# A change to a kernel

A Trainium2 kernel in Tile. Each change is traced through the code before it is run; then its result is given, and at the end why.

## The inputs

From the reference program:

~~~python
kernel_name = 'mk_adaln_attn_ffn_d2_seqx_r8_71c9fd'
~~~

The reference program's inputs, by name, type and shape:

~~~text
x: float32 [64, 32, 512]
itok_B_78_3631: int32 [64]
itok_B_0_4: int32 [64]
itok_B_6_15: int32 [64]
itok_B_0_7: int32 [64]
L0_cond_log_dt: float32 [32]
L0_cond_C: float32 [32, 64, 2]
L0_cond_log_A_real: float32 [32, 64]
L0_cond_A_imag: float32 [32, 64]
L0_cond_D: float32 [32]
L0_attn_wq: float32 [512, 6144]
L0_attn_wkv: float32 [512, 8256]
L0_attn_wo: float32 [4096, 512]
L0_cond2_weight: float32 [512, 512]
L0_cond2_bias: float32 [512]
L0_cond2_lora_A: float32 [5, 512, 32]
L0_cond2_lora_B: float32 [512, 32]
L0_ffn_w_gate: float32 [8, 170, 64]
L0_ffn_w_up: float32 [8, 170, 64]
L0_ffn_w_down: float32 [8, 64, 170]
L1_cond_base_weight: float32 [512, 512]
L1_cond_base_bias: float32 [512]
L1_cond_lora_A_w: float32 [32, 16, 512]
L1_cond_lora_B_w: float32 [32, 512, 16]
L1_attn_bv_q: float32 [4, 128]
L1_attn_bv_k: float32 [4, 128]
L1_attn_bv_v: float32 [4, 128]
L1_cond2_W: float32 [512, 512]
L1_cond2_Wr: float32 [8, 512]
L1_cond2_A: float32 [8, 16, 512]
L1_cond2_B: float32 [8, 512, 16]
L1_ffn_W_base: float32 [512, 512]
L1_ffn_b_base: float32 [512]
L1_ffn_W_router: float32 [8, 512]
L1_ffn_b_router: float32 [8]
L1_ffn_lora_A: float32 [8, 512, 16]
L1_ffn_lora_B: float32 [8, 16, 512]
~~~

## The kernel

This version passes the check below. Parts that the changes do not touch are left out, as marked.

~~~python
import math
from contextlib import ExitStack
import concourse.bass as bass
import concourse.tile as tile
from concourse import bass_isa, mybir
from concourse._compat import with_exitstack
F32 = mybir.dt.float32
F32R = mybir.dt.float32r
F16 = mybir.dt.float16
I32 = mybir.dt.int32
AF = mybir.ActivationFunctionType
ALU = mybir.AluOpType
AX = mybir.AxisListType
PSUM = bass.MemoryType.PSUM
P = 128
NB, S, D = 64, 32, 512
NT = NB * S
NC4 = D // P
MAGIC = 12582912.0
NEG = -3.0e38
def v(ap):
    return ap.bitcast(F32)
def const_array():
    import numpy as np
    p = np.arange(P)
    f = {}
    f["phase"] = np.where(p < 64, 0.25, 0.0)[:, None]
    f["halfpi"] = np.full((P, 1), math.pi / 2)
    f["par16"] = ((p[:, None] // 16) % 2 == np.arange(2)[None]) * 1.0
    f["b16sq"] = (p[:, None] // 16 == p[None] // 16) * 1.0
    f["sigma"] = np.where(p < 64, 1.0, -1.0)[:, None]
    f["blk16"] = (p[:, None] // 16 == np.arange(8)[None]) * 1.0
    f["iota32"] = np.tile(np.arange(32.0)[None], (P, 1))
    f["lidx"] = np.arange(4)[None] * 128.0 + p[:, None]
    f["grp32"] = (p // 32)[:, None] * 1.0
    f["mod16"] = (p % 16)[:, None] * 1.0
    f["causal"] = np.where(np.arange(32)[None] <= (p % 32)[:, None], 0.0, NEG)
    f["causT"] = ((p[:, None] // 32 == p[None] // 32) & (p[:, None] <= p[None])) * 1.0
    f["bd32"] = (p[:, None] // 32 == np.arange(4)[None]) * 1.0
    f["ident"] = np.eye(P)
    f["iota8"] = np.tile(np.arange(8.0)[None], (P, 1))
    f["iota1"] = np.tile(np.arange(1.0, 9.0)[None], (P, 1))
    f["tri8"] = np.tile((np.arange(8)[None] < np.arange(8)[:, None]).reshape(1, 64) * 1.0, (P, 1))
    off, cols = {}, []
    n = 0
    for k, a in f.items():
        off[k] = (n, n + a.shape[1])
        n += a.shape[1]
        cols.append(a.astype(np.float32))
    return np.ascontiguousarray(np.concatenate(cols, 1)), off
CST, COFF = const_array()
class Ctx:
    def __init__(self, ctx, tc, a):
        self.ctx, self.tc, self.nc, self.a = ctx, tc, tc.nc, a
        pool = ctx.enter_context(tc.tile_pool(name="cst", bufs=1))
        self.cpool = pool
        self.cst = pool.tile([P, CST.shape[1]], F32, name="cst")
        self.small = pool.tile([P, 32], F32, name="small")
    def c(self, name):
        lo, hi = COFF[name]
        return self.cst[:, lo:hi]
def exp_parts(nc, pool, x, n, tag):
    k = pool.tile([P, n], F32, tag=tag + "k", name=tag + "k")
    r = pool.tile([P, n], F32, tag=tag + "r", name=tag + "r")
    q = pool.tile([P, n], F32, tag=tag + "q", name=tag + "q")
    si = pool.tile([P, n], I32, tag=tag + "s", name=tag + "s")
    V = nc.vector
    V.tensor_scalar(k, x, 1.0 / math.log(2.0), MAGIC, ALU.mult, ALU.add)
    V.tensor_scalar(k, k, MAGIC, -126.0, ALU.subtract, ALU.max)
    V.scalar_tensor_tensor(r, k, -0.693145751953125, x, ALU.mult, ALU.add)
    V.scalar_tensor_tensor(r, k, -1.42860682030941723212e-6, r, ALU.mult, ALU.add)
    V.tensor_scalar(q, r, 1.0 / 5040, None, ALU.mult)
    for c in (1.0 / 720, 1.0 / 120, 1.0 / 24, 1.0 / 6, 0.5, 1.0):
        V.scalar_tensor_tensor(q, q, c, r, ALU.add, ALU.mult)
    V.tensor_scalar(si, k, 127.0, 8388608.0, ALU.add, ALU.mult)
    return q, si.bitcast(F32)
# ... lines 77 to 79 left out
def pow2_scale(nc, pool, m, top, tag):
    V = nc.vector
    e = pool.tile([P, 1], F32, tag=tag + "e", name=tag + "e")
    s = pool.tile([P, 1], F32, tag=tag + "sc", name=tag + "sc")
    i = pool.tile([P, 1], F32, tag=tag + "iv", name=tag + "iv")
    V.tensor_scalar(e, m, 1e-30, None, ALU.max)
    V.tensor_scalar(e.bitcast(I32), e.bitcast(I32), 0x7F800000, None, ALU.bitwise_and)
    V.tensor_scalar(i, e, 2.0 ** -top, None, ALU.mult)
    V.reciprocal(s, i)
    return s, i
S2PI = 6.283184
MAG2 = 12582912.0
def phase_conv(K, xT, hs, hinv, scratch, fscr, attn_start):
    nc, tc, a = K.nc, K.tc, K.a
    V, A, G = nc.vector, nc.scalar, nc.gpsimd
    with ExitStack() as ctx:
        up = ctx.enter_context(tc.tile_pool(name="up", bufs=1, side="right"))
        uhi = up.tile([P, NC4, S, NB], F16, name="uhi")
        ulo = up.tile([P, NC4, S, NB], F16, name="ulo")
        sm = ctx.enter_context(tc.tile_pool(name="ssm", bufs=1, side="right"))
        tctx = ctx.enter_context(ExitStack())
        fp = tctx.enter_context(tc.tile_pool(name="fold", bufs=1, side="right"))
        tr = tctx.enter_context(tc.tile_pool(name="trig", bufs=1, side="right"))
        kp = tctx.enter_context(tc.tile_pool(name="kp", bufs=1, space=PSUM))
        fps = tctx.enter_context(tc.tile_pool(name="fps", bufs=2, space=PSUM))
        st = sm.tile([P, 168], F32, name="st")
        nc.sync.dma_start(out=st, in_=a["ssm"])
        nc.sync.dma_start(out=K.cst, in_=a["cst"])
        li = sm.tile([P, NB], I32, name="li")
        nc.scalar.dma_start(out=li, in_=a["len"].partition_broadcast(P))
        w2n = fp.tile([P, NC4, D], F32, name="w2n")
        w3t = fp.tile([P, NC4, D], F32, name="w3t")
        a3 = fp.tile([P, NC4, 136], F32, name="a3")
        b2t = fp.tile([P, NC4, P], F32, name="b2t")
        us = []
        for c in range(NC4):
            nc.sync.dma_start(out=xT[:, c], in_=a["xr"][c])
            us.append(xT[:, c])
        for t, nm in ((w2n, "l1w2"), (w3t, "l1w3"), (a3, "ar3"), (b2t, "l1b2t")):
            nc.sync.dma_start(out=t, in_=a[nm])
        nc.sync.dma_start(out=K.small, in_=a["small"])
        ai = st[:, 64:96]
        X, Y = st[:, 96:128], st[:, 128:160]
        def t32(name, n=32):
            return sm.tile([P, n], F32, name=name)
        q, s = exp_parts(nc, sm, st[:, 0:64], 64, "e1")
        ex = t32("ex", 64)
        V.scalar_tensor_tensor(ex, q, 1.0, s, ALU.add, ALU.mult)
        dt, ar = ex[:, 0:32], ex[:, 32:64]
        dre, dim = t32("dre"), t32("dim")
        V.tensor_tensor(dim, ai, dt, ALU.mult)
        V.scalar_tensor_tensor(dre, ar, -1.0, dt, ALU.mult, ALU.mult)
        th = sm.tile([P, 2, 32], F32, name="th")
        kk = sm.tile([P, 2, 32], F32, name="kk")
        V.tensor_copy(th[:, 0], dim)
        V.tensor_scalar(th[:, 1], dim, 32.0, None, ALU.mult)
        V.tensor_scalar(kk, th, 1.0 / (2.0 * math.pi), MAGIC, ALU.mult, ALU.add)
        V.tensor_scalar(kk, kk, MAGIC, None, ALU.subtract)
        for c in (TP1, TP2, TP3):
            V.scalar_tensor_tensor(th, kk, -c, th, ALU.mult, ALU.add)
        V.tensor_scalar(th, th, 1.0 / (2.0 * math.pi), None, ALU.mult)
        io = K.c("iota32")
        def outer(eng, dst, col, n):
            eng.tensor_tensor(
                dst, col.unsqueeze(2).to_broadcast([P, 32, n]),
                io[:, 0:n].unsqueeze(1).to_broadcast([P, 32, n]), ALU.mult)
        mE = tr.tile([P, 32, 32], F32, name="mE")
        mU = tr.tile([P, 32, 16], F32, name="mU")
        d32 = t32("d32")
        V.tensor_scalar(d32, dre, 32.0, None, ALU.mult)
        outer(G, mU, d32, 16)
        outer(G, mE, dre, 32)
        fE = tr.tile([P, 32, 32], F32, name="fE")
        kE = tr.tile([P, 32, 32], F32, name="kE")
        fU = tr.tile([P, 32, 16], F32, name="fU")
        kU = tr.tile([P, 32, 16], F32, name="kU")
        aU = tr.tile([P, 32, 16], F32, name="aU")
        outer(V, fE, th[:, 0], 32)
        V.tensor_scalar(kE, fE, K.c("phase"), MAGIC, ALU.add, ALU.add)
        V.tensor_scalar(kE, kE, MAGIC, None, ALU.subtract)
        V.scalar_tensor_tensor(fE, fE, K.c("phase"), kE, ALU.add, ALU.subtract)
        outer(V, fU, th[:, 1], 16)
        V.tensor_scalar(kU, fU, MAGIC, None, ALU.add)
        V.tensor_scalar(kU, kU, MAGIC, None, ALU.subtract)
        V.tensor_tensor(fU, fU, kU, ALU.subtract)
        sn, sh = t32("sn"), t32("sh")
        A.activation(sn, th[:, 0], AF.Sin, scale=S2PI)
        A.activation(sh, th[:, 0], AF.Sin, scale=S2PI / 2)
        A.activation(fE, fE, AF.Sin, scale=S2PI)
        A.activation(aU, fU, AF.Abs)
        A.activation(fU, fU, AF.Sin, scale=S2PI)
        A.activation(aU, aU, AF.Sin, scale=-S2PI, bias=K.c("halfpi"))
        A.activation(mE, mE, AF.Exp)
        A.activation(mU, mU, AF.Exp)
        q2, s2 = exp_parts(nc, sm, dre, 32, "e2")
        em, er, ei, t0, t1 = t32("em"), t32("er"), t32("ei"), t32("t0"), t32("t1")
        V.tensor_tensor(em, q2, s2, ALU.mult)
        V.scalar_tensor_tensor(em, s2, -1.0, em, ALU.add, ALU.add)
        V.scalar_tensor_tensor(ei, em, 1.0, sn, ALU.add, ALU.mult)
        V.scalar_tensor_tensor(t0, sh, -2.0, sh, ALU.mult, ALU.mult)
        V.scalar_tensor_tensor(er, t0, 1.0, em, ALU.add, ALU.mult)
        V.tensor_tensor(er, er, t0, ALU.add)
        den, gr, gi, xs = t32("den"), t32("gr"), t32("gi"), t32("xs")
        V.tensor_tensor(den, ar, ar, ALU.mult)
        V.tensor_tensor(t1, ai, ai, ALU.mult)
        V.tensor_tensor(den, den, t1, ALU.add)
        V.reciprocal(den, den)
        V.tensor_scalar(xs, X, K.c("sigma"), None, ALU.mult)
        V.tensor_tensor(gr, ei, ai, ALU.mult)
        V.tensor_tensor(t0, er, ar, ALU.mult)
        V.tensor_tensor(gr, gr, t0, ALU.subtract)
        V.tensor_tensor(gr, gr, den, ALU.mult)
        V.tensor_tensor(gi, ei, ar, ALU.mult)
        V.tensor_tensor(t0, er, ai, ALU.mult)
        V.scalar_tensor_tensor(gi, gi, -1.0, t0, ALU.mult, ALU.subtract)
        V.tensor_tensor(gi, gi, den, ALU.mult)
        cr, ci = t32("cr"), t32("ci")
        V.tensor_tensor(cr, xs, gr, ALU.mult)
        V.tensor_tensor(t0, Y, gi, ALU.mult)
        V.tensor_tensor(cr, cr, t0, ALU.subtract)
        V.tensor_scalar(cr, cr, 2.0, None, ALU.mult)
        V.tensor_tensor(ci, xs, gi, ALU.mult)
# ... lines 202 to 207 left out
        V.tensor_tensor(aU, aU, cr.unsqueeze(2).to_broadcast(b16), ALU.mult)
        V.tensor_tensor(fU, fU, aU, ALU.add)
        V.tensor_tensor(fU, fU, mU, ALU.mult)
        ps = kp.tile([P, 4, 8, 32], F32, name="kps")
        for g in range(4):
            nc.tensor.matmul(
                ps[:, g].rearrange("p h b -> p (h b)"), fU[:, 8 * g:8 * g + 8].rearrange("p h a -> p (h a)"),
                fE[:, 8 * g:8 * g + 8].rearrange("p h b -> p (h b)"), start=True, stop=True)
        kt = tr.tile([P, 4, 2, 32], F32, name="kt")
        ksb = t32("ksb", 128).rearrange("p (g b) -> p g b", g=4)
        for b in range(4):
            r = slice(32 * b, 32 * b + 32)
            V.tensor_tensor(kt[r], ps[r, :, 2 * b:2 * b + 2],
                            K.c("par16")[r].unsqueeze(1).unsqueeze(3).to_broadcast([32, 4, 2, 32]), ALU.mult)
        V.tensor_tensor(ksb, kt[:, :, 0], kt[:, :, 1], ALU.add)
        V.tensor_tensor(ksb[:, :, 0], ksb[:, :, 0], st[:, 160:164], ALU.add)
        mx = sm.tile([P, 12], F32, name="mx")
        ma = sm.tile([P, 3], F32, name="ma")
        V.tensor_reduce(mx[:, 4:5], ksb, AX.XY, ALU.max, apply_absolute_value=True)
        for c in range(NC4):
            V.tensor_reduce(mx[:, c:c + 1], us[c], AX.X, ALU.max, apply_absolute_value=True)
        V.tensor_reduce(mx[:, 5:6], mx[:, 0:4], AX.X, ALU.max)
        G.partition_all_reduce(ma[:, 1:2], mx[:, 5:6], channels=P, reduce_op=bass_isa.ReduceOp.max)
        usc, ui = pow2_scale(nc, sm, ma[:, 1:2], 13, "us")
        G.partition_all_reduce(ma[:, 0:1], mx[:, 4:5], channels=P, reduce_op=bass_isa.ReduceOp.max)
        ks, ki = pow2_scale(nc, sm, ma[:, 0:1], 13, "ks")
        khl = sm.tile([P, 2, 4, 32], F16, name="khl")
        V.tensor_scalar(khl[:, 0], ksb, ks, None, ALU.mult)
        V.scalar_tensor_tensor(khl[:, 1], ksb, ks, khl[:, 0], ALU.mult, ALU.subtract)
        zz = sm.tile([32, P], F16, name="zz")
        G.memset(zz, 0.0)
        for w in range(2):
            nc.sync.dma_start(out=scratch[w, :, 0:128], in_=zz)
        for h in range(8):
            (nc.sync if h % 2 else nc.scalar).dma_start(
                out=bass.AP(
                    tensor=scratch.tensor, offset=h * 640 + 128,
                    ap=[[32, 16], [20480, 2], [5120, 4], [1, 32]]),
                in_=khl[16 * h:16 * h + 16])
        kab = sm.tile([P, 4], F32, name="kab")
        V.tensor_reduce(kab, ksb, AX.X, ALU.add, apply_absolute_value=True)
        pk = fps.tile([P, D], F32, tag="fps", name="pk")
        nc.tensor.matmul(pk[:, 0:4], K.c("b16sq"), kab, start=True, stop=True)
        V.tensor_reduce(mx[:, 6:7], pk[:, 0:4], AX.X, ALU.max)
        V.tensor_scalar(mx[:, 6:7], mx[:, 6:7], ks, None, ALU.mult)
        G.partition_all_reduce(ma[:, 2:3], mx[:, 6:7], channels=P, reduce_op=bass_isa.ReduceOp.max)
        csc, cinv = pow2_scale(nc, sm, ma[:, 2:3], -1, "cs")
        V.tensor_scalar(hinv, ki, ui, cinv, ALU.mult, ALU.mult)
        msk = sm.tile([P, NC4, NB], F32, name="msk")
        mf = sm.tile([P, NB], F32, name="mf")
        V.tensor_copy(mf, li)
        for c in range(NC4):
            V.tensor_scalar(msk[:, c], mf, K.c("lidx")[:, c:c + 1], None, ALU.is_gt)
        for c in range(NC4):
            u3 = us[c].rearrange("p (s b) -> p s b", s=S)
            A.activation(uhi[:, c], u3, AF.Identity, scale=usc)
            V.scalar_tensor_tensor(ulo[:, c], u3, usc, uhi[:, c], ALU.mult, ALU.subtract)
        def fold(lhs, rhs, n, dst, name):
            p_ = fps.tile([P, D], F32, tag="fps", name="fp" + name)
            for m in range(NC4):
                nc.tensor.matmul(p_[:, :n], lhs(m), rhs[:, m], start=m == 0, stop=m == NC4 - 1)
            o_ = fp.tile([P, D], F32, tag="fo", name="fo" + name, bufs=2)
            A.activation(o_[:, :n], p_[:, :n], AF.Copy)
            nc.sync.dma_start(out=dst, in_=o_[:, :n])
        for d in range(NC4):
            fold(lambda m: w2n[:, m, d * P:d * P + P], w3t, D, fscr[d], f"w{d}")
            fold(lambda m: w2n[:, m, d * P:d * P + P], a3, 136, fscr[5 + d][:, 0:136], f"a{d}")
        fold(lambda m: b2t[:, m], w3t, D, fscr[4], "b")
        fold(lambda m: b2t[:, m], a3, 136, fscr[9][:, 0:136], "g")
        tctx.close()
        first = attn_start()
        tp = ctx.enter_context(tc.tile_pool(name="tp", bufs=4, side="right", reuse_waits="tile"))
        hp = ctx.enter_context(tc.tile_pool(name="hp", bufs=3, side="right", reuse_waits="tile"))
        cp = ctx.enter_context(tc.tile_pool(name="cp", bufs=4, space=PSUM, reuse_waits="tile"))
        pss = {}
        for g in range(8):
            T = tp.tile([P, 2, 4, D], F16, tag="T", name=f"T{g}")
            for w in range(2):
                nc.sync.dma_start(out=T[:, w], in_=bass.AP(
                    tensor=scratch.tensor, offset=w * 20480 + 4 * g * 640 + 1,
                    ap=[[1, P], [640, 4], [1, D]]))
            for c in range(NC4):
                if g % 2 == 0:
                    pss[c] = cp.tile([P, 8, NB], F32, tag="cps", name=f"cps{g}_{c}")
                ps = pss[c]
                for h in range(4):
                    ho = 4 * (g % 2) + h
                    for j in range(c + 1):
                        dl = (c - j) * P
                        for i, (wt, wu) in enumerate(((0, uhi), (0, ulo), (1, uhi))):
                            nc.tensor.matmul(
                                ps[:, ho], T[:, wt, h, dl:dl + P], wu[:, j, 4 * g + h],
                                start=(j == 0 and i == 0), stop=(j == c and i == 2))
                if g % 2 == 1:
                    g8 = 8 * (g // 2)
                    t = hp.tile([P, 8, NB], F32, tag="ht", name=f"ht{g}_{c}")
                    V.scalar_tensor_tensor(
                        t, ps, csc, msk[:, c].unsqueeze(1).to_broadcast([P, 8, NB]), ALU.mult, ALU.mult)
                    hi, lo = (hs[:, w, c].rearrange("p (b s) -> p s b", s=S)[:, g8:g8 + 8] for w in range(2))
                    A.activation(hi, t, AF.Copy)
                    V.tensor_tensor(lo, t, hi, ALU.subtract)
        for c in range(NC4):
            nc.sync.dma_start(out=xT[:, c], in_=a["xt"][:, c])
    return first
class Attn:
    def __init__(self, K, ctx):
        tc = K.tc
        self.K = K
        self.wr = ctx.enter_context(tc.tile_pool(name="wraw", bufs=4))
        self.wp = ctx.enter_context(tc.tile_pool(name="wsp", bufs=2))
        self.sm = ctx.enter_context(tc.tile_pool(name="wsm", bufs=2))
    def weights(self, pair, hinv):
        K = self.K
        nc, a = K.nc, K.a
        V, A, G = nc.vector, nc.scalar, nc.gpsimd
        wr, wp, sm = self.wr, self.wp, self.sm
        raw = []
        mx = sm.tile([P, 4], F32, tag="mx", name=f"mx{pair}")
        for m in range(4):
            t = wr.tile([P, 1024], F32, tag="raw", name=f"raw{pair}_{m}")
            nc.sync.dma_start(out=t, in_=a["wall"][pair, m])
            V.tensor_reduce(mx[:, m:m + 1], t, AX.X, ALU.max, apply_absolute_value=True)
            raw.append(t)
        ma = sm.tile([P, 4], F32, tag="ma", name=f"ma{pair}")
        G.partition_all_reduce(ma, mx, channels=P, reduce_op=bass_isa.ReduceOp.max)
        s = sm.tile([P, 4], F32, tag="s", name=f"s{pair}")
        iv = sm.tile([P, 4], F32, tag="iv", name=f"iv{pair}")
        V.tensor_scalar(s, ma, 1e-30, None, ALU.max)
        V.tensor_scalar(s.bitcast(I32), s.bitcast(I32), 0x7F800000, None, ALU.bitwise_and)
        V.tensor_scalar(iv, s, 2.0 ** -13, None, ALU.mult)
        V.reciprocal(s, iv)
        sc = sm.tile([P, 2], F32, tag="sc", name=f"sc{pair}")
        ws = []
        for m in range(4):
            t = wp.tile([P, 2, 1024], F16, tag=f"w{m}", name=f"w{pair}_{m}")
            A.activation(t[:, 0], raw[m], AF.Identity, scale=s[:, m:m + 1])
            V.scalar_tensor_tensor(t[:, 1], raw[m], s[:, m:m + 1], t[:, 0], ALU.mult, ALU.subtract)
            ws.append(t)
        V.tensor_scalar(iv[:, 0:3], iv[:, 0:3], hinv, 2.0 ** 22, ALU.mult, ALU.mult)
        V.scalar_tensor_tensor(sc[:, 0:1], iv[:, 0:1], 192.0 ** -0.5, iv[:, 1:2], ALU.mult, ALU.mult)
        V.tensor_scalar(sc[:, 0:1], sc[:, 0:1], 1e-30, None, ALU.max)
        V.tensor_tensor(sc[:, 1:2], iv[:, 2:3], iv[:, 3:4], ALU.mult)
        return ws, sc
def phase_attn(K, at_, first, hs, hinv, xT, tasks, after_tasks):
    nc, tc, a = K.nc, K.tc, K.a
    V, A, G, PE = nc.vector, nc.scalar, nc.gpsimd, nc.tensor
    TG = 512
    NG = NT // TG
    with ExitStack() as ctx:
        pr = ctx.enter_context(tc.tile_pool(name="qkv", bufs=2, reuse_waits="tile"))
        sp = ctx.enter_context(tc.tile_pool(name="soft", bufs=2, reuse_waits="tile"))
        bdp = ctx.enter_context(tc.tile_pool(name="bdp", bufs=1, reuse_waits="tile"))
        pj = ctx.enter_context(tc.tile_pool(name="pj", bufs=3, space=PSUM, reuse_waits="tile"))
        ps_s = ctx.enter_context(tc.tile_pool(name="ps_s", bufs=1, space=PSUM, reuse_waits="tile"))
        pv = ctx.enter_context(tc.tile_pool(name="pv", bufs=1, space=PSUM, reuse_waits="tile"))
        po = ctx.enter_context(tc.tile_pool(name="po", bufs=2, space=PSUM, reuse_waits="tile"))
        NBD = 2
        bds = []
        for i in range(NBD):
            t = bdp.tile([P, 2, 8, P], F16, name=f"bd{i}")
            G.memset(t, 0.0)
            bds.append(t)
        C22 = 2.0 ** -22
        weights = lambda pair: at_.weights(pair, hinv)
        K.apsum = lambda name: po.tile([P, TG], F32, tag="po", name=name)
        PAIRS = ((0, 0), (0, 1), (1, 0))
        def split(dst_hi, dst_lo, ps, scale):
            A.activation(dst_hi, ps, AF.Copy, scale=scale)
            V.scalar_tensor_tensor(dst_lo, ps, scale, dst_hi, ALU.mult, ALU.subtract)
        def proj_qk(st):
            n, g = st["n"], st["g"]
            tsl = slice(g * TG, (g + 1) * TG)
            qk = []
            for m, w in ((0, st["w"][0]), (1, st["w"][1])):
                t = pr.tile([P, 2, 2, TG], F16, tag=f"qk{m}", name=f"qk{m}_{n}")
                for h in range(2):
                    ps = pj.tile([P, TG], F32, tag="pj", name=f"pj{m}{h}_{n}")
# ... lines 385 to 390 left out
                    split(t[:, 0, h], t[:, 1, h], ps, C22)
                qk.append(t)
            st["qk"] = qk
        def proj_v(st):
            n, g, wv = st["n"], st["g"], st["w"][2]
            vt = pr.tile([P, 2, 4, 256], F16, tag="v", name=f"v_{n}")
            for j2 in range(2):
                ps = pj.tile([P, 2, 256], F32, tag="pj", name=f"pjv{j2}_{n}")
# ... lines 399 to 408 left out
        def scores(st):
            n, qk = st["n"], st["qk"]
            ss = ps_s.tile([P, 8, P], F32, tag="ss", name=f"ss_{n}")
            for h in range(2):
                for j in range(4):
                    for i, (x, y) in enumerate(PAIRS):
                        PE.matmul(ss[:, 4 * h + j], qk[0][:, x, h, j * P:j * P + P], qk[1][:, y, h, j * P:j * P + P],
                                  start=i == 0, stop=i == 2)
            st["ss"] = ss
        def softmax(st):
            n, ss, sc = st["n"], st["ss"], st["sc"]
            sf = sp.tile([P, 8, 32], F32, tag="sf", name=f"sf_{n}")
            for b in range(4):
                r = slice(32 * b, 32 * b + 32)
                A.activation(sf[r], ss[r, :, r], AF.Copy)
            V.tensor_tensor(sf, sf, K.c("causal").unsqueeze(1).to_broadcast([P, 8, 32]), ALU.add)
            m = sp.tile([P, 8], F32, tag="st", name=f"st_{n}")
            V.tensor_reduce(m, sf, AX.X, ALU.max)
            V.tensor_tensor(sf, sf, m.unsqueeze(2).to_broadcast([P, 8, 32]), ALU.subtract)
            A.activation(sf, sf, AF.Exp, scale=sc[:, 0:1])
            V.tensor_reduce(m, sf, AX.X, ALU.add)
            V.reciprocal(m, m)
            V.tensor_tensor(sf, sf, m.unsqueeze(2).to_broadcast([P, 8, 32]), ALU.mult)
            ph = sp.tile([P, 2, 8, 32], F16, tag="ph", name=f"ph_{n}")
            A.activation(ph[:, 0], sf, AF.Copy, scale=2.0 ** 14)
            V.scalar_tensor_tensor(ph[:, 1], sf, 2.0 ** 14, ph[:, 0], ALU.mult, ALU.subtract)
            pt = sp.tile([P, 2, 8, 32], F16, tag="pt", name=f"pt_{n}")
            V.transpose(pt.rearrange("p x j q -> p (x j q)"), ph.rearrange("p x j q -> p (x j q)"))
            bd = bds[st["i"] % NBD]
            for b in range(4):
                r = slice(32 * b, 32 * b + 32)
                A.activation(bd[r, :, :, r], pt[r], AF.Copy)
            st["bd"] = bd
        def attend(st):
            n, vt, bd = st["n"], st["v"], st["bd"]
            at = pr.tile([P, 2, 2, TG], F16, tag="at", name=f"at_{n}")
            for h in range(2):
                ps = pv.tile([P, TG], F32, tag="pv", name=f"pv{h}_{n}")
                for j in range(4):
                    for i, (x, y) in enumerate(PAIRS):
                        PE.matmul(ps[:, j * P:j * P + P], vt[:, x, j, h * P:h * P + P], bd[:, y, 4 * h + j],
                                  start=i == 0, stop=i == 2)
                split(at[:, 0, h], at[:, 1, h], ps, 2.0 ** -14)
            st["at"] = at
        def outproj(st):
            n, g, at, wo, sc = st["n"], st["g"], st["at"], st["w"][3], st["sc"]
            tsl = slice(g * TG, (g + 1) * TG)
            for c in range(NC4):
                ps = po.tile([P, TG], F32, tag="po", name=f"po{c}_{n}")
                i = 0
                for h in range(2):
                    for x, y in PAIRS:
                        PE.matmul(ps, wo[:, x, h * D + c * P:h * D + c * P + P], at[:, y, h],
                                  start=i == 0, stop=i == 5)
                        i += 1
                V.scalar_tensor_tensor(xT[:, c, tsl], ps, sc[:, 1:2], xT[:, c, tsl], ALU.mult, ALU.add)
        prev = None
        nxt = first
        for it in range(16 * NG):
            pair, g = divmod(it, NG)
            if g == 0:
                w, sc = nxt
            st = {"n": f"{pair}_{g}", "g": g, "i": it, "w": w, "sc": sc}
            proj_qk(st)
            if prev is not None:
# ... lines 474 to 488 left out
def split_r(nc, pool, src, shape, tag, name, bufs=None):
    t = pool.tile([P, 2] + shape, F32R, tag=tag, name=name, bufs=bufs)
    nc.scalar.activation(t[:, 0], src, AF.Copy)
    nc.vector.tensor_tensor(t[:, 1], src, v(t[:, 0]), ALU.subtract)
    return t
PR3 = ((0, 0), (0, 1), (1, 0))
FG = 1360
NM = 11
HW_ = 680
def bg_tasks(K, pool, tscr, fscr, wscr):
    nc, a = K.nc, K.a
    V, A = nc.vector, nc.scalar
    sg = pool.tile([P, 4 + NM, 8], F32, name="tsgn", bufs=1)
    ab = pool.tile([P, 4], F32, name="tabs", bufs=1)
    s = pool.tile([P, 4], F32, name="tsum", bufs=1)
    sc = K.cpool.tile([P, 3, 3], F32, name="tsc")
    K.tsc = sc
    def raw_tile(name):
        return pool.tile([P, HW_], F32, tag="raw", name="r" + name)
    def scale(m):
        if m == 0:
            nc.sync.dma_start(out=sg, in_=a["tsgn"])
        t = raw_tile(f"fl{m}")
        nc.sync.dma_start(out=t, in_=a["tflat"][m])
        V.tensor_reduce(ab[:, m:m + 1], t, AX.X, ALU.add, apply_absolute_value=True)
        if m == 2:
            nc.gpsimd.partition_all_reduce(s[:, 0:3], ab[:, 0:3], channels=P, reduce_op=bass_isa.ReduceOp.add)
            V.tensor_scalar(sc[:, 0], s[:, 0:3], 1.0 / 87040.0, None, ALU.mult)
            V.tensor_scalar(sc[:, 1], sc[:, 0], 0.5, None, ALU.mult)
            V.tensor_scalar(sc[:, 2], sc[:, 0], -0.5, None, ALU.mult)
    def tern(m, c, half):
        w, k0, nk = (HW_, 4 * half, 4) if m < 2 else (D, 0, 8)
        row = c if m < 2 else 4 + c
        raw = raw_tile(f"t{m}_{c}_{half}")[:, :w]
        src = a["tgu"][m, c][:, half * HW_:half * HW_ + HW_] if m < 2 else a["tdn"][c]
        dst = tscr[m * 4 + c][:, half * HW_:half * HW_ + HW_] if m < 2 else tscr[8 + c][:, :D]
        nc.sync.dma_start(out=raw, in_=src)
        rv = raw.rearrange("p (k o) -> p k o", k=nk)
        V.tensor_tensor(rv, rv, sg[:, row, k0:k0 + nk].unsqueeze(2).to_broadcast([P, nk, w // nk]), ALU.mult)
        t = pool.tile([P, HW_], F32, tag="res", name=f"tt{m}_{c}_{half}")[:, :w]
        V.tensor_scalar(t, raw, K.tsc[:, 1, m:m + 1], None, ALU.is_gt)
        V.scalar_tensor_tensor(t, raw, K.tsc[:, 2, m:m + 1], t, ALU.is_lt, ALU.subtract)
        nc.sync.dma_start(out=dst, in_=t)
    def split(src, slot, name):
        raw = raw_tile("s" + name)[:, :D]
        nc.sync.dma_start(out=raw, in_=src)
        for w in range(2):
            t = pool.tile([P, HW_], F32R, tag="res", name=f"s{w}{name}")[:, :D]
            if w == 0:
                A.activation(t, raw, AF.Copy)
                hi = t
            else:
                V.tensor_tensor(t, raw, v(hi), ALU.subtract)
            nc.sync.dma_start(out=wscr[w, slot], in_=v(t))
    tasks = [lambda m=m: scale(m) for m in range(3)]
    tasks += [lambda m=m, c=c, h=h: tern(m, c, h) for m in range(2) for c in range(4) for h in range(2)]
    tasks += [lambda c=c: tern(2, c, 0) for c in range(NM)]
    for c in range(NC4):
        tasks.append(lambda c=c: split(a["l1w1"][:, c], c, f"w1{c}"))
        tasks.append(lambda c=c: split(fscr[c], 4 + c, f"wc{c}"))
    tasks.append(lambda: split(fscr[4], 8, "bc"))
    tasks.append(lambda: split(a["l1b3"], 9, "b3"))
    return tasks
class Cond2W:
    def __init__(self, K, ctx, psum):
        nc, tc, a = K.nc, K.tc, K.a
        V, A, PE = nc.vector, nc.scalar, nc.tensor
        wp = ctx.enter_context(tc.tile_pool(name="fwA", bufs=1, side="right", reuse_waits="tile"))
        w2 = wp.tile([P, 2, NC4, D], F32R, name="w2")
        la = wp.tile([P, 2, NC4, P], F32R, name="la")
        lb = wp.tile([P, 2, D], F32R, name="lb")
        mk = wp.tile([P, NB], F32, name="mk")
        self.w2, self.la, self.lb, self.mk = w2, la, lb, mk
        with tc.tile_pool(name="fraw", bufs=1, side="right", reuse_waits="tile") as rp:
            li = rp.tile([P, NB], I32, name="li2")
            nc.sync.dma_start(out=li, in_=a["lab"].partition_broadcast(P))
            V.tensor_copy(mk, li)
            V.tensor_scalar(mk, mk, K.c("grp32"), 0.5, ALU.is_equal, ALU.mult)
            ra = rp.tile([P, NC4, 160], F32, name="ra")
            nc.sync.dma_start(out=ra, in_=a["c2a"])
            rb = rp.tile([P, D], F32, name="rb")
            nc.sync.dma_start(out=rb, in_=a["c2b"])
            r4 = rp.tile([32, D], F32, name="r4")
            nc.sync.dma_start(out=r4, in_=a["c2a4"])
            A.activation(lb[:, 0], rb, AF.Copy)
            V.tensor_tensor(lb[:, 1], rb, v(lb[:, 0]), ALU.subtract)
            for l in range(4):
                V.tensor_tensor(ra[:, :, 32 * l:32 * l + 32], ra[:, :, 32 * l:32 * l + 32], ra[:, :, 128:160], ALU.subtract)
            A.activation(la[:, 0], ra[:, :, 0:P], AF.Copy)
            V.tensor_tensor(la[:, 1], ra[:, :, 0:P], v(la[:, 0]), ALU.subtract)
            for c in range(NC4):
                rw = rp.tile([P, D], F32, tag="rw", name=f"rw{c}")
                nc.sync.dma_start(out=rw, in_=a["c2w"][:, c])
                ps = psum(f"a4b{c}")
                PE.matmul(ps, r4[:, c * P:c * P + P], rb[0:32, :], start=True, stop=True)
                V.scalar_tensor_tensor(rw, ps, 0.5, rw, ALU.mult, ALU.add)
                A.activation(w2[:, 0, c], rw, AF.Copy)
                V.tensor_tensor(w2[:, 1, c], rw, v(w2[:, 0, c]), ALU.subtract)
def phase_l0ffn(K, cw, xT, scr, after_cond):
    nc, tc, a = K.nc, K.tc, K.a
    V, A, G, PE = nc.vector, nc.scalar, nc.gpsimd, nc.tensor
    TG = 512
    NG = NT // TG
    w2, la, lb, mk = cw.w2, cw.la, cw.lb, cw.mk
    with ExitStack() as ctx:
        zp = ctx.enter_context(tc.tile_pool(name="fz", bufs=1, reuse_waits="tile"))
        ep = ctx.enter_context(tc.tile_pool(name="fe", bufs=2, reuse_waits="tile"))
        wp = ctx.enter_context(tc.tile_pool(name="fw", bufs=1, reuse_waits="tile"))
        hpool = ctx.enter_context(tc.tile_pool(name="fh", bufs=3, reuse_waits="tile"))
        ps_p = ctx.enter_context(tc.tile_pool(name="fps", bufs=4, space=PSUM, reuse_waits="tile"))
        acc_p = ctx.enter_context(tc.tile_pool(name="facc", bufs=4, space=PSUM, reuse_waits="tile"))
        def psum(name):
            return ps_p.tile([P, TG], F32, tag="ps", name=name)
        tg = wp.tile([P, 2, NC4, FG], F32R, name="tg")
        td = wp.tile([P, NM, D], F32R, name="td")
# ... lines 604 to 611 left out
        def cond2(g):
# ... lines 613 to 620 left out
            am = ep.tile([P, TG], F32, tag="am", name=f"am{g}")
# ... lines 622 to 624 left out
            z = zp.tile([P, 2, NC4, TG], F32R, tag="z", name=f"z{g}", bufs=2)
            for n in range(NC4):
# ... lines 627 to 634 left out
                b = K.small[:, n:n + 1]
                A.activation(z[:, 0, n], ps, AF.Identity, bias=b)
                V.scalar_tensor_tensor(z[:, 1, n], ps, b, v(z[:, 0, n]), ALU.add, ALU.subtract)
            zs[g] = z
        def ffn(g):
            z = zs[g]
            tsl = slice(g * TG, (g + 1) * TG)
            acc = [acc_p.tile([P, TG], F32, tag="acc", name=f"acc{g}_{n}") for n in range(NC4)]
            def down(m, h):
                mm = min(P, FG - m * P)
                for n in range(NC4):
                    for y in range(2):
                        PE.matmul(acc[n], td[:mm, m, n * P:n * P + P], h[:mm, y],
                                  start=m == 0 and y == 0, stop=m == NM - 1 and y == 1)
            prev = None
            for m in range(NM):
                mm = min(P, FG - m * P)
                pp = []
                for w in range(2):
# ... lines 654 to 660 left out
                sl = ep.tile([P, TG], F32, tag="sl", name=f"sl{g}_{m}")
                h = hpool.tile([P, 2, TG], F32R, tag="h", name=f"h{g}_{m}")
# ... lines 663 to 680 left out
class L1W:
    def __init__(self, K, ctx, fscr, wscr):
        nc, tc, a = K.nc, K.tc, K.a
        wp = ctx.enter_context(tc.tile_pool(name="lw", bufs=1, side="right", reuse_waits="tile"))
        self.w1 = wp.tile([P, 2, NC4, D], F32R, name="w1")
        self.ar2 = wp.tile([P, NC4, 136], F32, name="ar2")
        self.ar3 = wp.tile([P, NC4, 136], F32, name="ar3")
        self.gb = wp.tile([P, 136], F32, name="gb")
        self.bc = wp.tile([P, 2, D], F32R, name="bc")
        self.b3 = wp.tile([P, 2, D], F32R, name="b3")
# ... lines 691 to 698 left out
def phase_l1(K, lw, xT, wscr, out):
    nc, tc, a = K.nc, K.tc, K.a
    V, A, G, PE = nc.vector, nc.scalar, nc.gpsimd, nc.tensor
    TG = 512
    NG = NT // TG
    w1, bc, b3, ar2, ar3, gb = lw.w1, lw.bc, lw.b3, lw.ar2, lw.ar3, lw.gb
    ident = K.c("ident")
    with ExitStack() as ctx:
        sp = ctx.enter_context(tc.tile_pool(name="lsm", bufs=1, reuse_waits="tile"))
        ps_p = ctx.enter_context(tc.tile_pool(name="lps", bufs=5, space=PSUM, reuse_waits="tile"))
        pt_p = ctx.enter_context(tc.tile_pool(name="lpt", bufs=1, space=PSUM, reuse_waits="tile"))
        pr_p = ctx.enter_context(tc.tile_pool(name="lpr", bufs=1, space=PSUM, reuse_waits="tile"))
        def psum(name):
            return ps_p.tile([P, TG], F32, tag="ps", name=name)
        wc = sp.tile([P, 2, NC4, D], F32R, name="wc")
        for w in range(2):
            nc.sync.dma_start(out=v(wc[:, w]), in_=wscr[w, 4:8].rearrange("c p n -> p c n"))
        ad = sp.tile([P, 8], I32, name="ad")
        nc.sync.dma_start(out=ad, in_=a["adp"])
        af = sp.tile([P, 8], F32, name="af")
        V.tensor_copy(af, ad)
        ai = sp.tile([P, 8], I32, name="ai")
        V.tensor_scalar(ai, af, 16.0, K.c("mod16"), ALU.mult, ALU.add)
        li = sp.tile([P, 16], I32, name="li3")
        nc.sync.dma_start(out=li, in_=a["lang"])
        lf = sp.tile([P, 16], F32, name="lf")
        V.tensor_copy(lf, li)
        lbias = sp.tile([P, 16, 8], F32, name="lbias")
# ... lines 727 to 730 left out
        ab = sp.tile([P, 12], F32, name="ab")
        V.tensor_scalar(ab, bv, -1.0, None, ALU.mult)
        V.tensor_tensor(ab, ab, bv, ALU.max)
        al = sp.tile([P, 12], F32, name="al")
        G.partition_all_reduce(al, ab, channels=P, reduce_op=bass_isa.ReduceOp.add)
        bd = sp.tile([P, 12], F32, name="bd")
# ... lines 737 to 739 left out
        qk = sp.tile([P, 4], F32, name="qkb")
        V.tensor_tensor(qk, bd[:, 0:4], bd[:, 4:8], ALU.mult)
        vb = bd[:, 8:12]
        xp = ctx.enter_context(tc.tile_pool(name="lx", bufs=2, reuse_waits="tile"))
        gp = ctx.enter_context(tc.tile_pool(name="lg", bufs=2, reuse_waits="tile"))
        ep = ctx.enter_context(tc.tile_pool(name="le", bufs=1, reuse_waits="tile"))
        e2 = ctx.enter_context(tc.tile_pool(name="le2", bufs=2, reuse_waits="tile"))
        ys = {}
        def base(w, xs, n, name, stop):
            ps = psum(name)
            i = 0
            for c in range(NC4):
                for x, y in PR3:
                    PE.matmul(ps, w[:, x, c, n * P:n * P + P], xs[:, y, c], start=i == 0, stop=stop and i == 11)
                    i += 1
            return ps
        def cond(g):
# ... lines 757 to 759 left out
            for u in range(2):
                q = 2 * g + u
                ag = gp.tile([P, D], F32, tag="ag", name=f"ag{q}")
                bg = gp.tile([P, D], F32, tag="bg", name=f"bg{q}")
# ... lines 764 to 768 left out
                pt = pt_p.tile([P, NC4, P], F32, tag="pt", name=f"pt{q}")
# ... lines 770 to 778 left out
                hm = e2.tile([P, 256], F32, tag="hm", name=f"hm{q}")
# ... lines 780 to 782 left out
            y = xp.tile([P, NC4, TG], F32, tag="y", name=f"y{g}", bufs=1)
# ... lines 784 to 791 left out
        def attn(g):
            y = ys[g]
            for h in range(4):
                yq = e2.tile([P, TG], F32, tag="yq", name=f"yq{g}_{h}")
                A.activation(yq, y[:, h], AF.Copy, scale=qk[:, h:h + 1])
                pt = pt_p.tile([P, 4, P], F32, tag="pt", name=f"pty{g}_{h}")
# ... lines 798 to 802 left out
                yt = e2.tile([P, 4, P], F32, tag="yt", name=f"yt{g}_{h}")
                A.activation(yt, pt, AF.Copy)
                sg = e2.tile([P, 4, P], F32, tag="sg", name=f"sg{g}_{h}")
# ... lines 806 to 812 left out
        def router(src, ar, name, extra=None):
            pr = pr_p.tile([P, 4, 256], F32, tag="pr", name=name)
            for j in range(4):
                for c in range(NC4):
                    PE.matmul(pr[:, j, 0:136], src[:, c, j * P:j * P + P], ar[:, c], start=c == 0,
                              stop=c == NC4 - 1 and extra is None)
                if extra is not None:
                    PE.matmul(pr[:, j, 0:136], extra[:, j], gb, start=False, stop=True)
            return pr
        def expert_t(pr, gates, name, full):
            gh = ep.tile([P, 4, P], F32, tag="gh", name="gh" + name)
            V.tensor_tensor(gh.rearrange("p j (e r) -> p j e r", e=8), pr[:, :, 0:P].rearrange("p j (e r) -> p j e r", e=8),
                            gates.unsqueeze(3).to_broadcast([P, 4, 8, 16]), ALU.mult)
            pt = pt_p.tile([P, 4, P], F32, tag="pt", name="ptg" + name)
            for j in range(4):
                PE.transpose(pt[:, j], gh[:, j], ident)
            f = None
            if full:
                f = ep.tile([P, 4, P], F32, tag="gf", name="gf" + name)
                A.activation(f, pt, AF.Copy)
            return split_r(nc, ep, pt, [4, P], "ghs" + name[0], "ghs" + name), f
        B3 = [P, 4, 8]
        B4 = [P, 4, 8, 8]
        def small(tag, name, shape=B3):
            return ep.tile(shape, F32, tag=tag, name=tag + name)
        def moe(g):
# ... lines 839 to 865 left out
            o = xp.tile([P, NC4, TG], F32, tag="o", name=f"o{g}", bufs=1)
            def part(n):
                ps = base(wc, xs, n, f"po1{g}_{n}", True)
                V.scalar_tensor_tensor(o[:, n], ps, K.small[:, 8 + n:9 + n], xg[:, n], ALU.add, ALU.add)
# ... lines 870 to 914 left out
def adaln_stack_kernel(ctx, tc, a, out):
    nc = tc.nc
    K = Ctx(ctx, tc, a)
    kscr = nc.dram_tensor("kscr", (2, 32, 640), F16, kind="Internal").ap()
    tscr = nc.dram_tensor("tscr", (8 + NM, P, FG), F32, kind="Internal").ap()
    fscr = nc.dram_tensor("fscr", (10, P, D), F32, kind="Internal").ap()
    wscr = nc.dram_tensor("wscr", (2, 10, P, D), F32, kind="Internal").ap()
    xp = ctx.enter_context(tc.tile_pool(name="xT", bufs=1))
    xT = xp.tile([P, NC4, NT], F32, name="xT")
    right = ctx.enter_context(ExitStack())
    keep = {}
    with ExitStack() as c1:
        hp = c1.enter_context(tc.tile_pool(name="hs", bufs=1))
        hs = hp.tile([P, 2, NC4, NT], F16, name="hs")
        hinv = hp.tile([P, 1], F32, name="hinv")
        at_ = Attn(K, c1)
        first = phase_conv(K, xT, hs, hinv, kscr, fscr, lambda: at_.weights(0, hinv))
        tqc = ExitStack()
        tq = tqc.enter_context(tc.tile_pool(name="tq", bufs=2, side="right", reuse_waits="tile"))
        def after_tasks():
            tqc.close()
            keep["cw"] = Cond2W(K, right, K.apsum)
        phase_attn(K, at_, first, hs, hinv, xT, bg_tasks(K, tq, tscr, fscr, wscr), after_tasks)
    def after_cond():
        right.close()
        keep["lw"] = L1W(K, ctx, fscr, wscr)
    phase_l0ffn(K, keep["cw"], xT, tscr, after_cond)
    phase_l1(K, keep["lw"], xT, wscr, out)
def _wt(w):
    return w.T.reshape(NC4, P, -1).transpose(1, 0, 2)
_TRIPLES = ((1, 2, 3), (1, 4, 5), (1, 7, 6), (2, 4, 6), (2, 5, 7), (3, 4, 7), (3, 6, 5))
# ... lines 946 to 958 left out
def _layout(I):
# ... lines 960 to 965 left out
    C = I["L0_cond_C"]
    c0, c1 = C[..., 0].T, C[..., 1].T
    st[:, 0:32] = I["L0_cond_log_dt"][None]
    st[:, 32:64] = np.tile(I["L0_cond_log_A_real"].T, (2, 1))
    st[:, 64:96] = np.tile(I["L0_cond_A_imag"].T, (2, 1))
# ... lines 971 to 999 left out
    d["c2b"] = np.tile(I["L0_cond2_lora_B"].T, (4, 1))
    d["lab"] = I["itok_B_0_4"]
    sm = np.zeros((P, 32), np.float32)
# ... lines 1003 to 1020 left out
def kernel(**inputs):
# ... lines 1022 to 1027 left out
    aps = {
        k: nc.dram_tensor(k, w.shape, mybir.dt.from_np(w.dtype), kind="ExternalInput").ap()
        for k, w in arrays.items()
    }
    out = nc.dram_tensor("xout", (P, NC4, NT), F32, kind="ExternalOutput").ap()
# ... lines 1033 to 1038 left out
~~~

## The check

Each version is built for the chip and then run in the instruction-level simulator with its race detector on. The run must end, and the outputs must be finite and agree with the reference within bounds. A version can fail by a data race, a semaphore race, a deadlock, NaN or inf, wrong values, a read of memory that it has not written, or a refusal by the build. The simulator fills memory that was never written with NaN and refuses most reads of bytes that still belong to an earlier tile. Tile gives a tile its slot at its first write; tiles of one tag take their slots in the order in which the code first writes them, while other ready work may be reordered; a deadlock over slots is found when the kernel is built.

## Change 1, to the kernel above

~~~diff
--- before.py
+++ after.py
@@ -118,6 +118,14 @@
         for t, nm in ((w2n, "l1w2"), (w3t, "l1w3"), (a3, "ar3"), (b2t, "l1b2t")):
             nc.sync.dma_start(out=t, in_=a[nm])
         nc.sync.dma_start(out=K.small, in_=a["small"])
+        mx = sm.tile([P, 12], F32, name="mx")
+        ma = sm.tile([P, 3], F32, name="ma")
+        zz = sm.tile([32, P], F16, name="zz")
+        G.memset(zz, 0.0)
+        for w in range(2):
+            nc.gpsimd.dma_start(out=scratch[w, :, 0:128], in_=zz)
+        for c in range(NC4):
+            A.activation(uhi[:, c].rearrange("p s b -> p (s b)"), us[c], AF.Square, scale=2.0 ** -20, accum_out=mx[:, c:c + 1])
         ai = st[:, 64:96]
         X, Y = st[:, 96:128], st[:, 128:160]
         def t32(name, n=32):
@@ -172,6 +180,17 @@
         A.activation(mE, mE, AF.Exp)
         A.activation(mU, mU, AF.Exp)
         q2, s2 = exp_parts(nc, sm, dre, 32, "e2")
+        V.tensor_reduce(mx[:, 5:6], mx[:, 0:4], AX.X, ALU.max)
+        G.partition_all_reduce(ma[:, 1:2], mx[:, 5:6], channels=P, reduce_op=bass_isa.ReduceOp.max)
+        ub = sm.tile([P, 1], I32, name="ub")
+        V.tensor_scalar(ma[:, 1:2], ma[:, 1:2], 1e-30, None, ALU.max)
+        V.tensor_scalar(ub, ma[:, 1:2].bitcast(I32), 23, None, ALU.logical_shift_right)
+        V.tensor_scalar(ub, ub, 127 + 2, None, ALU.add)
+        V.tensor_scalar(ub, ub, 1, None, ALU.logical_shift_right)
+        V.tensor_scalar(ub, ub, 23, None, ALU.logical_shift_left)
+        ui, usc = t32("ui", 1), t32("usc", 1)
+        V.tensor_scalar(ui, ub.bitcast(F32), 2.0 ** (20 - 14), None, ALU.mult)
+        V.reciprocal(usc, ui)
         em, er, ei, t0, t1 = t32("em"), t32("er"), t32("ei"), t32("t0"), t32("t1")
         V.tensor_tensor(em, q2, s2, ALU.mult)
         V.scalar_tensor_tensor(em, s2, -1.0, em, ALU.add, ALU.add)
@@ -208,6 +227,23 @@
         V.tensor_tensor(aU, aU, cr.unsqueeze(2).to_broadcast(b16), ALU.mult)
         V.tensor_tensor(fU, fU, aU, ALU.add)
         V.tensor_tensor(fU, fU, mU, ALU.mult)
+        def fold(lhs, rhs, n, dst, name):
+            p_ = fps.tile([P, D], F32, tag="fps", name="fp" + name)
+            for m in range(NC4):
+                nc.tensor.matmul(p_[:, :n], lhs(m), rhs[:, m], start=m == 0, stop=m == NC4 - 1)
+            o_ = fp.tile([P, D], F32, tag="fo", name="fo" + name, bufs=2)
+            A.activation(o_[:, :n], p_[:, :n], AF.Copy)
+            nc.gpsimd.dma_start(out=dst, in_=o_[:, :n])
+        folds = []
+        for d in range(NC4):
+            folds.append((lambda m, d=d: w2n[:, m, d * P:d * P + P], w3t, D, fscr[d], f"w{d}"))
+            folds.append((lambda m, d=d: w2n[:, m, d * P:d * P + P], a3, 136, fscr[5 + d][:, 0:136], f"a{d}"))
+        folds.append((lambda m: b2t[:, m], w3t, D, fscr[4], "b"))
+        folds.append((lambda m: b2t[:, m], a3, 136, fscr[9][:, 0:136], "g"))
+        for f in folds[:2]:
+            fold(*f)
+        for c in range(NC4):
+            A.activation(uhi[:, c], us[c].rearrange("p (s b) -> p s b", s=S), AF.Identity, scale=usc)
         ps = kp.tile([P, 4, 8, 32], F32, name="kps")
         for g in range(4):
             nc.tensor.matmul(
@@ -221,25 +257,15 @@
                             K.c("par16")[r].unsqueeze(1).unsqueeze(3).to_broadcast([32, 4, 2, 32]), ALU.mult)
         V.tensor_tensor(ksb, kt[:, :, 0], kt[:, :, 1], ALU.add)
         V.tensor_tensor(ksb[:, :, 0], ksb[:, :, 0], st[:, 160:164], ALU.add)
-        mx = sm.tile([P, 12], F32, name="mx")
-        ma = sm.tile([P, 3], F32, name="ma")
         V.tensor_reduce(mx[:, 4:5], ksb, AX.XY, ALU.max, apply_absolute_value=True)
-        for c in range(NC4):
-            V.tensor_reduce(mx[:, c:c + 1], us[c], AX.X, ALU.max, apply_absolute_value=True)
-        V.tensor_reduce(mx[:, 5:6], mx[:, 0:4], AX.X, ALU.max)
-        G.partition_all_reduce(ma[:, 1:2], mx[:, 5:6], channels=P, reduce_op=bass_isa.ReduceOp.max)
-        usc, ui = pow2_scale(nc, sm, ma[:, 1:2], 13, "us")
         G.partition_all_reduce(ma[:, 0:1], mx[:, 4:5], channels=P, reduce_op=bass_isa.ReduceOp.max)
         ks, ki = pow2_scale(nc, sm, ma[:, 0:1], 13, "ks")
         khl = sm.tile([P, 2, 4, 32], F16, name="khl")
         V.tensor_scalar(khl[:, 0], ksb, ks, None, ALU.mult)
-        V.scalar_tensor_tensor(khl[:, 1], ksb, ks, khl[:, 0], ALU.mult, ALU.subtract)
-        zz = sm.tile([32, P], F16, name="zz")
-        G.memset(zz, 0.0)
-        for w in range(2):
-            nc.sync.dma_start(out=scratch[w, :, 0:128], in_=zz)
+        gate = V.scalar_tensor_tensor(khl[:, 1], ksb, ks, khl[:, 0], ALU.mult, ALU.subtract).ins
+        qs = (nc.sync, nc.scalar, nc.gpsimd)
         for h in range(8):
-            (nc.sync if h % 2 else nc.scalar).dma_start(
+            qs[h % 3].dma_start(
                 out=bass.AP(
                     tensor=scratch.tensor, offset=h * 640 + 128,
                     ap=[[32, 16], [20480, 2], [5120, 4], [1, 32]]),
@@ -255,27 +281,18 @@
         V.tensor_scalar(hinv, ki, ui, cinv, ALU.mult, ALU.mult)
         msk = sm.tile([P, NC4, NB], F32, name="msk")
         mf = sm.tile([P, NB], F32, name="mf")
-        V.tensor_copy(mf, li)
-        for c in range(NC4):
-            V.tensor_scalar(msk[:, c], mf, K.c("lidx")[:, c:c + 1], None, ALU.is_gt)
-        for c in range(NC4):
-            u3 = us[c].rearrange("p (s b) -> p s b", s=S)
-            A.activation(uhi[:, c], u3, AF.Identity, scale=usc)
-            V.scalar_tensor_tensor(ulo[:, c], u3, usc, uhi[:, c], ALU.mult, ALU.subtract)
-        def fold(lhs, rhs, n, dst, name):
-            p_ = fps.tile([P, D], F32, tag="fps", name="fp" + name)
-            for m in range(NC4):
-                nc.tensor.matmul(p_[:, :n], lhs(m), rhs[:, m], start=m == 0, stop=m == NC4 - 1)
-            o_ = fp.tile([P, D], F32, tag="fo", name="fo" + name, bufs=2)
-            A.activation(o_[:, :n], p_[:, :n], AF.Copy)
-            nc.sync.dma_start(out=dst, in_=o_[:, :n])
-        for d in range(NC4):
-            fold(lambda m: w2n[:, m, d * P:d * P + P], w3t, D, fscr[d], f"w{d}")
-            fold(lambda m: w2n[:, m, d * P:d * P + P], a3, 136, fscr[5 + d][:, 0:136], f"a{d}")
-        fold(lambda m: b2t[:, m], w3t, D, fscr[4], "b")
-        fold(lambda m: b2t[:, m], a3, 136, fscr[9][:, 0:136], "g")
+        with tc.issue_after(gate):
+            for c in range(NC4):
+                u3 = us[c].rearrange("p (s b) -> p s b", s=S)
+                V.scalar_tensor_tensor(ulo[:, c], u3, usc, uhi[:, c], ALU.mult, ALU.subtract)
+            V.tensor_copy(mf, li)
+            for c in range(NC4):
+                V.tensor_scalar(msk[:, c], mf, K.c("lidx")[:, c:c + 1], None, ALU.is_gt)
+        for f in folds[2:]:
+            fold(*f)
         tctx.close()
-        first = attn_start()
+        with tc.issue_after(gate):
+            first = attn_start()
         tp = ctx.enter_context(tc.tile_pool(name="tp", bufs=4, side="right", reuse_waits="tile"))
         hp = ctx.enter_context(tc.tile_pool(name="hp", bufs=3, side="right", reuse_waits="tile"))
         cp = ctx.enter_context(tc.tile_pool(name="cp", bufs=4, space=PSUM, reuse_waits="tile"))
~~~

### Trace

1. Hunks in order.
- Hunk 1: moves `mx`, `ma`, `zz` up; the zero DMAs to `scratch[w, :, 0:128]` go to the gpsimd queue; adds four `AF.Square` activations writing `uhi[:, c]` (F16) with `accum_out=mx[:, c:c + 1]`.
- Hunk 2: moves the reduce into `mx[:, 5:6]` and the all-reduce into `ma[:, 1:2]` up; builds `ub` (I32 [P,1]) with shifts and an add; new `ui`, `usc`.
- Hunk 3: `fold` moves up (tags `fps` in PSUM, bufs 2; `fo`, bufs 2), stores on gpsimd; two folds run early; the four `uhi` Identity writes move up.
- Hunk 4: removes the max-abs scale; names `gate`; the `khl` DMAs rotate over three queues.
- Hunk 5: `ulo`, `mf`, `msk` and `attn_start()` go under `tc.issue_after(gate)`; eight folds stand between `msk` and `attn_start()`.

2. Square pass. `us[c]` is `xT[:, c]`, [128, 2048] F32, written by the `xr` DMA earlier in program order; the output `p (s b)` is 32·64 = 2048 wide. The values (x·2^-20)² are about 2^-40 and underflow in F16, so nothing overflows. Does the sum underflow too? The Trainium skill, "ScalarE activation tables: per-element evaluation and per-set limits", says the accumulator output adds the fp32 results along the free dim, so `mx[:, c]` = m = 2^-40·Σx², about 2^-29 for unit data over 2048 elements, far above the `1e-30` floor. Whether the accumulator starts at zero in each instruction the Trainium skill does not say; a carried sum only enlarges the bound. Columns 0 to 3 are all written before `mx[:, 0:4]` is reduced. All four `uhi[:, c]` are overwritten in hunk 3 before `ulo` or a matmul reads them.

3. Exponent arithmetic as intended. With e = floor(log2 m), the first shift gives E = 127 + e; m = 2^-29 gives 98. Adding 129 gives 227, shifting right gives 113, shifting left by 23 gives the float 2^-14. In general 128 + floor(e/2) is the exponent field, so the float is 2^(1+floor(e/2)). For e = 2k, sqrt(m) < 2^(k+0.5); for e = 2k+1, sqrt(m) < 2^(k+1). The float therefore exceeds sqrt(m) ≥ 2^-20·max|x|. `ui` = 2^6 times it, so |x|·`usc` < 2^14, inside F16 range. `usc` and `ui` are exact reciprocal powers of two, and `hinv` = `ki`·`ui`·`cinv` undoes the scale.

4. Does each instruction do that arithmetic? The Trainium skill, "DVE: scalar operands, raw-bit mode, write accounting and state across instructions", states that logical shifts are exact on the 32-bit lane and that in raw-bit mode an immediate is a raw pattern, so 23 and 1 are shift counts. Each shift stands alone in its instruction, I32 in and I32 out, with no arithmetic op beside it. `V.tensor_scalar(ub, ub, 127 + 2, None, ALU.add)` is on the fp32 path: 98 converts to 98.0, the sum 227.0 is an integer below 2^24 and converts back exactly. `ma[:, 1:2]` is positive after the `max`, so no sign bit enters. Whether the builder accepts these ops is not printed, and nothing printed forbids the operands.

5. Precision. The bound is looser than max-abs. For unit data sqrt(Σx²) is about 45, `ub` is 2^-14, `ui` = 2^-8, `usc` = 2^8. The old scale put a maximum near 5 at 2^13·1.25, `usc` = 2^11. Three bits of headroom are given up. `uhi` holds 11 bits and `ulo` the remainder, of size about 2^8·2^-12 = 2^-4, well above the F16 normal floor 2^-14. The pair keeps about 22 bits. Downstream `t` = `ps`·`csc` with `csc` bounding the kernel's absolute sum below 1, so `hs` stays under 2^14 as before and is about eight times smaller. The `2.0 ** 22` in `weights` cancels `C22` and depends on neither scale. Accuracy shifts marginally.

6. Fold slots. First writes of tag `fps` in code order: `fpw0`, `fpa0`, `pk`, `fpw1`, `fpa1`, up to `fpg`, over two banks. `fpw0` is released by its Copy into `fow0`; `pk` takes that slot; `fpw1` takes the slot of `fpa0`; `fpa1` needs either `fpw1` released by its Copy or `pk` released by the reduce into `mx[:, 6:7]`, which depends on `kab` and `ksb`, not on any fold. `fo` slots free when the gpsimd store completes. No cycle forms. Each group starts with `start=m == 0` in its own bank, and the Copy reads only `[:, :n]`. The lambdas bind `d=d`, so the deferred calls use d = 0..3 correctly. All ten destinations `fscr[0..9]` remain: w gives 0 to 3, a gives 5 to 8, b gives 4, g gives 9. The stores are F32 to F32. The inputs `w2n`, `w3t`, `a3`, `b2t` are loaded above hunk 1.

7. ScalarE neighbours. The moved `uhi` writes read `usc`, which depends on the Square pass, a DVE reduce and the all-reduce, all earlier in code. The write-after-write on `uhi` and the read of `usc` are tile accesses, for which Tile generates the semaphores. No hand-written wait existed in the removed blocks.

8. `scratch` writes. Zeros cover columns 0:128 of each 640-wide row. The `khl` pattern is unchanged: h = 0 starts at 128 and spans 16·32 = 512 to column 640; g steps 8 rows; w steps 20480 = 32·640. The ranges are disjoint from the zeros and from each other, so queue choice needs no order among them. Queues: h = 0, 3, 6 sync; 1, 4, 7 scalar; 2, 5 gpsimd, each F16 to F16 with 16·8 runs of 64 bytes. Are the `T` loads on `nc.sync` ordered after writes from gpsimd? The Trainium skill, "DMA: Bandwidth & Descriptors", says a shared queue does not order a read after a write; only the completion semaphore does. The old sync placement thus gave no order, and the order comes from the tracked access to `scratch`, written before and read after in program order. The same holds for `fscr`, read in `split`.

9. `issue_after(gate)`. The edges run from the `khl[:, 1]` instruction to later DVE instructions. A cycle needs `gate` to depend on one of them. `gate` reads `ksb`, `ks`, `khl[:, 0]`, none produced from `ulo`, `msk` or the weight tiles. `khl` takes a fresh slot in `sm`. In `weights`, the four `raw` tiles fit `bufs=4` and are released after `gate`, which nothing before `gate` needs. `hinv` is written ahead of `attn_start()` in code. `mf` is copied before `msk`, and `msk` and `ulo` are written before the conv loop reads them. The final reload of `xT[:, c]` follows every reader of `us[c]`.

10. Space: `ub`, `ui`, `usc` replace three [P,1] tiles; PSUM pools are unchanged. Lines 202 to 207 are left out and not touched.

11. Weighing. No race, stale read, cycle or value fault follows from the printed lines. The remaining risks are a build refusal of the integer ops or `accum_out`, then the looser scale. The riskiest new access is the Square pass writing scrap into `uhi`, closed by `A.activation(uhi[:, c], us[c].rearrange(...), AF.Identity, scale=usc)` for all four c. The forecast is a pass.

Verdict before the run: it passes the check (chance of passing: 73 in 100).

### Result

The version produced NaN or inf.

~~~text
NonfiniteError: dt.float32@sf_0_0_1699_set:[[256, 128], [1, 256]]_scaled_and_biased has 15872 nonfinite elements, 48.4375%
~~~

## Trying a fix

The message names `sf_0_0` after the scale inside an activation: 15872 nonfinite of 32768. Each causal 32 by 32 block masks 496 entries, and 4·8 blocks give exactly 15872, so only masked entries fail, in `A.activation(sf, sf, AF.Exp, scale=sc[:, 0:1])`. They hold about -3.0e38, which leaves fp32 once the scale passes about 1.13. `V.tensor_scalar(ui, ub.bitcast(F32), 2.0 ** (20 - 14), None, ALU.mult)` makes `ui` about eight times the old one. `hinv` carries it into `iv[:, 0:3]`, and `sc[:, 0:1]` multiplies two of those columns, hence about 64 times. Step 5 followed `hs` but not this square. A repair that shrinks the mask must give it room for the larger scale and, with the `1e-30` floor kept, keep its exponential zero at that floor. Shrinking the causal entry does both and keeps the cheap bound; restoring `ui` would undo it.

~~~diff
--- before.py
+++ after.py
@@ -35,5 +35,5 @@
     f["grp32"] = (p // 32)[:, None] * 1.0
     f["mod16"] = (p % 16)[:, None] * 1.0
-    f["causal"] = np.where(np.arange(32)[None] <= (p % 32)[:, None], 0.0, NEG)
+    f["causal"] = np.where(np.arange(32)[None] <= (p % 32)[:, None], 0.0, NEG * 2.0 ** -12)
     f["causT"] = ((p[:, None] // 32 == p[None] // 32) & (p[:, None] <= p[None])) * 1.0
     f["bd32"] = (p[:, None] // 32 == np.arange(4)[None]) * 1.0
~~~

The mask becomes about -7.3e34, finite for scales up to about 4600. The old version passed with scales below about 1.13, so 64 times that is near 73. At the floor of 1e-30 the product is still about -7e4, so masked weights are zero, and scores vanish beside the mask. No space or order changes. What remains is a fault hidden behind the first: accuracy under the looser input scale, or a race among the moved DMAs. Chance of passing: 80 in 100.

The patched version passed the check.

The run confirms that a smaller mask cures the overflow; the patched version was not run on a chip. It keeps the whole change and gives up mask magnitude alone, and `sc[:, 0:1]` still has no upper bound, so above about 4600 it overflows again. The eight and 64 times hold for the unit data step 5 assumed. "near 73" is too high: since `sc[:, 0:1]` is 2^n·0.0722, the largest value that could pass was 0.58, and 64 times that is 37.

## Why change 1 failed

The deciding rule is that a finite mask stays finite only if mask·scale stays within fp32, and no line bounded that product; it stayed in range in the earlier kernel on these inputs, where the max-abs `ui` was smaller. The Trainium skill, "ScalarE: Activation LUTs", states that exp gives 0 for −Inf after scale and bias, the wanted masked value. So the checker objects to a value that the page treats as harmless. By that page the masked weights are zero before and after the patch: the patch removes the overflow that the check reports, and no wrong output of the changed kernel is shown.

The trace in hindsight. Step 5 stopped short: "The `2.0 ** 22` in `weights` cancels `C22` and depends on neither scale. Accuracy shifts marginally." The constant is independent of the scale, but the line that holds it also multiplies by `hinv`. Step 3 had "`hinv` = `ki`·`ui`·`cinv` undoes the scale" and step 5 implied `ui` eight times larger for unit data, yet neither followed `hinv` to `sc[:, 0:1]`. The assumption was that every reader of `hinv` multiplies data that shrank by the same factor. No step visited `softmax`, where `K.c("causal")` adds an unscaled constant before the Exp applies `sc`, and `sc` had only a floor, `1e-30`. Step 11's "No race, stale read, cycle or value fault follows" was thus false, and its risk ranking missed this. The patched version keeps the integer ops, `accum_out` and the looser scale, and it passes.

To carry over. When a change loosens a data-dependent scale, follow its inverse to every reader and count the power at which it enters. Where it multiplies a fixed constant such as a mask value near the fp32 limit, compute the threshold at which the product overflows.
